# V projection moved from the sa banks to the sb banks with its bias add on the Vector engine, a separate V store stage, and a new stage order for iterations 0 to 2

A Trainium2 kernel in raw Bass, reviewed for correctness before it was run.

## The reference

~~~python
import numpy as np
import jax
import jax.numpy as jnp
def _softmax(x, axis=-1):
    return jax.nn.softmax(x, axis=axis)
def _gelu(x):
    return jax.nn.gelu(x, approximate=True)
def _silu(x):
    return jax.nn.silu(x)
def _sigmoid(x):
    return jax.nn.sigmoid(x)
def _layernorm(x, axis=-1, eps=1e-05):
    m = jnp.mean(x, axis=axis, keepdims=True)
    v = jnp.var(x, axis=axis, keepdims=True)
    return (x - m) / jnp.sqrt(v + eps)
def _scatter_add(tgt, idx, src, axis=0):
    return tgt.at[idx].add(src)
def _segment_sum(src, seg, n):
    return jax.ops.segment_sum(src, seg, n)
kernel_name = 'mk_seq_preln_d1_jaxref_r4_b1bb38'
def setup_inputs(seed: int=0):
    np.random.seed(seed)
    _w = jnp.asarray
    def _L0_attn_setup():
        import jax, jax.numpy as jnp
        import numpy as np
        B, N, D, H = (4, 1024, 256, 16)
        HD = D // H
        MLP = 4 * D
        def _ln(x, w, b):
            m = x.mean(-1, keepdims=True)
            v = x.var(-1, keepdims=True)
            return (x - m) / jnp.sqrt(v + 1e-05) * w + b
        key = jax.random.key(seed)
        ks = jax.random.split(key, 12)
        s = 1.0 / np.sqrt(D)
        sm = 1.0 / np.sqrt(MLP)
        return {'q_x': jax.random.normal(ks[0], (B, N, D), jnp.float32), 'ln1_w': jnp.ones((D,), jnp.float32), 'ln1_b': jnp.zeros((D,), jnp.float32), 'wq': jax.random.normal(ks[1], (D, D), jnp.float32) * s, 'bq': jnp.zeros((D,), jnp.float32), 'wk': jax.random.normal(ks[2], (D, D), jnp.float32) * s, 'bk': jnp.zeros((D,), jnp.float32), 'wv': jax.random.normal(ks[3], (D, D), jnp.float32) * s, 'bv': jnp.zeros((D,), jnp.float32), 'wo': jax.random.normal(ks[4], (D, D), jnp.float32) * s, 'bo': jnp.zeros((D,), jnp.float32), 'ln2_w': jnp.ones((D,), jnp.float32), 'ln2_b': jnp.zeros((D,), jnp.float32), 'fc_w': jax.random.normal(ks[5], (D, MLP), jnp.float32) * s, 'fc_b': jnp.zeros((MLP,), jnp.float32), 'proj_w': jax.random.normal(ks[6], (MLP, D), jnp.float32) * sm, 'proj_b': jnp.zeros((D,), jnp.float32)}
    _L0_attn_in = _L0_attn_setup()
    def _L0_ffn_setup():
        import jax, jax.numpy as jnp
        import numpy as np
        NEG_INF = -1e+30
        K = 2
        key = jax.random.key(seed)
        ks = jax.random.split(key, 5)
        B, S, D, O, E = (8, 512, 256, 256, 8)
        scale = 1.0 / np.sqrt(D)
        return {'x': jax.random.normal(ks[0], (B, S, D), dtype=jnp.float32), 'gate_w': jax.random.normal(ks[1], (E, D), dtype=jnp.float32) * scale, 'gate_b': jnp.zeros((E,), dtype=jnp.float32), 'expert_w': jax.random.normal(ks[2], (E, O, D), dtype=jnp.float32) * scale, 'expert_b': jnp.zeros((E, O), dtype=jnp.float32)}
    _L0_ffn_in = _L0_ffn_setup()
    _d = {'L0_attn_q_x': _L0_attn_in['q_x'], 'L0_attn_ln1_w': _L0_attn_in['ln1_w'], 'L0_attn_ln1_b': _L0_attn_in['ln1_b'], 'L0_attn_wq': _L0_attn_in['wq'], 'L0_attn_bq': _L0_attn_in['bq'], 'L0_attn_wk': _L0_attn_in['wk'], 'L0_attn_bk': _L0_attn_in['bk'], 'L0_attn_wv': _L0_attn_in['wv'], 'L0_attn_bv': _L0_attn_in['bv'], 'L0_attn_wo': _L0_attn_in['wo'], 'L0_attn_bo': _L0_attn_in['bo'], 'L0_attn_ln2_w': _L0_attn_in['ln2_w'], 'L0_attn_ln2_b': _L0_attn_in['ln2_b'], 'L0_attn_fc_w': _L0_attn_in['fc_w'], 'L0_attn_fc_b': _L0_attn_in['fc_b'], 'L0_attn_proj_w': _L0_attn_in['proj_w'], 'L0_attn_proj_b': _L0_attn_in['proj_b'], 'L0_ffn_gate_w': _L0_ffn_in['gate_w'], 'L0_ffn_gate_b': _L0_ffn_in['gate_b'], 'L0_ffn_expert_w': _L0_ffn_in['expert_w'], 'L0_ffn_expert_b': _L0_ffn_in['expert_b']}
    _x0 = _d['L0_attn_q_x']
    _d['L0_attn_q_x'] = jax.random.normal(jax.random.fold_in(jax.random.key(seed), 1), (4, 2048, 256), dtype=_x0.dtype)
    del _x0
    return _d
def reference(L0_attn_q_x, L0_attn_ln1_w, L0_attn_ln1_b, L0_attn_wq, L0_attn_bq, L0_attn_wk, L0_attn_bk, L0_attn_wv, L0_attn_bv, L0_attn_wo, L0_attn_bo, L0_attn_ln2_w, L0_attn_ln2_b, L0_attn_fc_w, L0_attn_fc_b, L0_attn_proj_w, L0_attn_proj_b, L0_ffn_gate_w, L0_ffn_gate_b, L0_ffn_expert_w, L0_ffn_expert_b):
    def _L0_attn_ref(q_x, ln1_w, ln1_b, wq, bq, wk, bk, wv, bv, wo, bo, ln2_w, ln2_b, fc_w, fc_b, proj_w, proj_b):
        import jax, jax.numpy as jnp
        import numpy as np
        B, N, D, H = (4, 1024, 256, 16)
        HD = D // H
        MLP = 4 * D
        def _ln(x, w, b):
            m = x.mean(-1, keepdims=True)
            v = x.var(-1, keepdims=True)
            return (x - m) / jnp.sqrt(v + 1e-05) * w + b
        b, n, c = q_x.shape
        xn = _ln(q_x, ln1_w, ln1_b)
        q = (xn @ wq + bq).reshape(b, n, H, HD).transpose(0, 2, 1, 3)
        k = (xn @ wk + bk).reshape(b, n, H, HD).transpose(0, 2, 1, 3)
        v = (xn @ wv + bv).reshape(b, n, H, HD).transpose(0, 2, 1, 3)
        fq = jax.nn.elu(q) + 1.0
        fk = jax.nn.elu(k) + 1.0
        kv = jnp.einsum('bhnd,bhne->bnde', fk, v)
        qkv = jnp.einsum('bhnd,bnde->bhne', fq, kv)
        k_sum = fk.sum(axis=1)
        qk = jnp.einsum('bhnd,bnd->bhn', fq, k_sum)
        attn = qkv / (qk[..., None] + 1e-06)
        attn = attn.transpose(0, 2, 1, 3).reshape(b, n, c)
        attn = attn @ wo + bo
        x = q_x + attn
        h = _ln(x, ln2_w, ln2_b)
        h = jax.nn.gelu(h @ fc_w + fc_b, approximate=False)
        return x + (h @ proj_w + proj_b)
    def _L0_ffn_ref(x, gate_w, gate_b, expert_w, expert_b):
        import jax, jax.numpy as jnp
        import numpy as np
        NEG_INF = -1e+30
        K = 2
        pooled = x.mean(axis=1)
        logits = pooled @ gate_w.T + gate_b
        topk_vals, _ = jax.lax.top_k(logits, K)
        min_topk = topk_vals[:, -1:]
        masked = jnp.where(logits < min_topk, -jnp.inf, logits)
        gates = jax.nn.softmax(masked, axis=-1)
        expert_out = jax.nn.gelu(jnp.einsum('bsd,eod->beso', x, expert_w) + expert_b[None, :, None, :], approximate=False)
        return jnp.einsum('be,beso->bso', gates, expert_out)
    x = L0_attn_q_x
    x = x + _L0_attn_ref(_layernorm(x, axis=-1), L0_attn_ln1_w, L0_attn_ln1_b, L0_attn_wq, L0_attn_bq, L0_attn_wk, L0_attn_bk, L0_attn_wv, L0_attn_bv, L0_attn_wo, L0_attn_bo, L0_attn_ln2_w, L0_attn_ln2_b, L0_attn_fc_w, L0_attn_fc_b, L0_attn_proj_w, L0_attn_proj_b)
    x = x + _L0_ffn_ref(_layernorm(x, axis=-1), L0_ffn_gate_w, L0_ffn_gate_b, L0_ffn_expert_w, L0_ffn_expert_b)
    return x
_drawn_inputs = setup_inputs
def setup_inputs(seed=0):
    import zlib
    import numpy as np
    out = dict(_drawn_inputs(seed))
    spreads = {'L0_attn_ln1_w': (1.0, 0.2),
     'L0_attn_ln1_b': (0.0, 0.672),
     'L0_attn_bq': (0.0, 0.8),
     'L0_attn_bk': (0.0, 0.8),
     'L0_attn_bv': (0.0, 0.591),
     'L0_attn_bo': (0.0, 0.1),
     'L0_attn_ln2_w': (1.0, 0.2),
     'L0_attn_ln2_b': (0.0, 0.1),
     'L0_attn_fc_b': (0.0, 0.1),
     'L0_attn_proj_b': (0.0, 0.1),
     'L0_ffn_gate_b': (0.0, 0.1),
     'L0_ffn_expert_b': (0.0, 0.35)}
    factors = {'L0_attn_wq': 3.303}
    for name, (base, spread) in spreads.items():
        noise = np.random.default_rng([zlib.crc32(name.encode()), seed]).standard_normal(out[name].shape)
        drawn = base * np.exp(spread * noise) if base else spread * noise
        out[name] = jnp.asarray(drawn.astype(out[name].dtype))
    for name, factor in factors.items():
        out[name] = (out[name] * factor).astype(out[name].dtype)
    return out
~~~

## The kernel before

This version passed the check below.

Parts that the change does not touch are left out, as marked.

~~~python
import numpy as np
from contextlib import ExitStack
import concourse.bass as bass
from concourse import mybir
BATCH, SEQ, D = 4, 2048, 256
H, HD = 16, 16
MLP = 4 * D
E = 8
TOP = 2
P = 128
NC = D // P
NM = MLP // P
T = 512
SUB = T // P
TILES = BATCH * SEQ // T
PER_BATCH = SEQ // T
RING = 4
XRING = 4
X2RING = 1
VRING = 2
SLOTS = 4
NQ = 4
QT = T // NQ
HALF = QT // 2
TB = 2
TA = 2 * TB
BLOCK = TA * H
KG = HALF // (2 * TA)
ROUNDS = 4
TERMS = ((0, 0), (1, 0), (0, 1))
EPS = 1e-5
DEN_EPS = 1e-6
LAG = {"L": 0, "DS": 0, "D1": 0, "X": 0, "DV": 0, "DQ": 0, "DK": 0, "K0": 1, "K1": 1, "VL": 1, "B0": 1, "B8": 1,
       "Y": 2, "YB": 2, "NS0": 2, "NL0": 2, "NS1": 2, "NL1": 2, "N0": 2, "N": 2, "A2": 2, "R": 2, "SA": 2, "H": 2, "J7": 3, "JA": 3, "XS": 4, "J2": 4, "Z": 4, "E": 4,
       "XL": 7, "F1": 7, "F3": 7, "F4": 7, "FX": 7, "F2": 7}
TAIL = ["DV", "DQ", "DK", "A2", "F1", "R", "B0", "F3", "F4", "SA", "H", "B8", "FX", "F2"]
HEAD_TAIL = ["XL", "E", "X", "J7", "JA", "YB", "G", "N", *TAIL]
FULL_TAIL = ["XL", "X", "J7", "JA", "YB", "E", "N", *TAIL]
MERGED = ["L", "XS", "M1", "J2", "Y", "NS0", "M2", "NL0", "K0", "DS", "Z", "M3", "NS1", "D1", "M4", "NL1", "VL", "N0", "K1"]
EARLY = ["L", "M1", "Y", "NS0", "M2", "NL0", "K0", "DS", "M3", "NS1", "D1", "M4", "NL1", "VL", "N0", "K1", "X", "J7", "JA", "YB",
         "N", "DV", "DQ", "A2", "R", "DK", "SA", "B0", "B8", "H"]
def experts(t):
    return [f"F1:{t}", f"F3:{t}", f"F4:{t}", f"FX:{t}"]
def iterations():
    yield 0, ["WV", "DS:0", "L:1", "D1", "X", "DV", "DS:1", "DQ", "L:2", "D1:1", "DK"]
    yield 1, ["X", "K0", "WS", "VL", "DV", "DQ", "DS:2", "DK", "D1:2", "B0", "B8", "K1"]
    yield 2, ["K0", "Y", "B1", "NS0", "X", "DV", "B2", "NL0", "DQ", "B3", "NS1", "NL1", "VL", "N0", "K1",
              "DK", "YB", "N", "A2", "R", "SA", "B0", "B8", "H"]
    yield 3, EARLY
    for i in range(4, 7):
        yield i, [
            s for t in EARLY for s in {"L": ["L", "XS"], "Y": ["J2", "Y"], "M3": ["Z", "M3"], "YB": ["YB", "E"]}.get(t, [t])]
    for i in range(7, TILES):
        yield i, MERGED + (HEAD_TAIL if i % PER_BATCH == PER_BATCH - 1 else FULL_TAIL)
    yield 16, ["XS", "M1", "J2", "Y", "NS0", "M2", "NL0", "K0", "Z", "M3", "NS1", "M4", "NL1", "VL", "N0", "K1", "XL",
               "J7", "JA", "YB", "E", "N", "F1", "F3", "F4", "A2", "R", "SA", "B0", "B8", "H", "FX", "F2"]
    yield 17, ["XS", "M1", "J2", "Y", "NS0", "M2", "NL0", "Z", "M3", "NS1", "M4", "NL1", "N0", "XL",
               "J7", "JA", "YB", "E", "N", "F1", "F3", "F4", "A2", "R", "SA", "H", "FX", "F2"]
    yield 18, ["XS", "C1", "J2", "C2", "Z", "C3", "C4", "XL:11", "J7", "JA", "E", "XS:15", "J2:15", "F1:11", "Z:15", "F3:11",
               "F4:11", "FX:11", "E:15", "F2:11", "G:15", "XL:12"]
# ... lines 61 to 64 left out
def of_round(r):
    return "BC" if r[0] == "M" else r[0], int(r[1]) - 1
def rounds(name):
    out = {}
    for r in range(ROUNDS):
        c, b = {
            "pw_full0": (1, 0), "pw_free0": (1, 0), "pw_full1": (1, 0), "pw_free1": (1, 0), "rest_ready": (2, 0),
            "sa_full0": (0, r % 2 == 0), "sa_free0": (0, r % 2 == 0), "sa_full1": (0, r % 2 == 0), "sa_free1": (0, r % 2 == 0),
            "sc_full": (0, r == 1), "sc_free": (0, r == 1),
        }[name]
        out.update({f"B{r + 1}": int(b), f"C{r + 1}": int(c), f"M{r + 1}": int(b) + int(c)})
    return out
INC = {
    "sa_full0": {"X": 1, "DV": 1, "DK": 1, **rounds("sa_full0")}, "sa_free0": {"X": 1, "DV": 1, "DK": 1, **rounds("sa_free0")},
    "sa_full1": {"X": 1, "DV": 1, "DK": 1, **rounds("sa_full1")}, "sa_free1": {"X": 1, "DV": 1, "DK": 1, **rounds("sa_free1")},
    "sb_full0": {"E": 1, "A2": 1}, "sb_free0": {"E": 1, "A2": 1}, "sb_full1": {"E": 1, "A2": 1}, "sb_free1": {"E": 1, "A2": 1},
    "pw_full0": {"WV": 1, "WS": 1, "DQ": 1, "F1": 1, "H": 1, "G": 1, **rounds("pw_full0")},
    "pw_free0": {"WV": 1, "WS": 1, "DQ": 1, "F1": 1, "H": 1, "G": 1, **rounds("pw_free0")},
    "pw_full1": {"DQ": 1, "F1": 1, "H": 1, **rounds("pw_full1")},
    "pw_free1": {"DQ": 1, "F1": 1, "H": 1, **rounds("pw_free1")},
    "sc_full": {"B8": 1, **rounds("sc_full")}, "sc_free": {"B8": 1, **rounds("sc_free")},
    "pj_full0": {"J7": 1, "F3": 1, "F2": 1}, "pj_free0": {"JA": 1, "F3": 1, "F2": 1},
    "pj_full1": {"J7": 1, "F3": 1, "F2": 1}, "pj_free1": {"JA": 1, "F3": 1, "F2": 1},
    "x_in": {"L": 16},
    "x2_out": {"XS": 16}, "x2_in": {"XL": 16},
    "var_ready": {"DS": 1, "A2": 1}, "rstd_ready": {"DS": 1, "A2": 1},
    "varz_ready": {"J2": 1}, "rstdz_ready": {"J2": 1},
    "xhat_ready": {"D1": 1},
    "f_ready": {"DQ": NC, "DK": NC},
    "q_out": {"DQ": 32}, "k_out": {"DK": 32}, "v_out": {"DV": 16 * 2 * SUB},
    "kq_in0": {"K0": 32 * NQ}, "kq_in1": {"K1": 32 * NQ}, "v_in": {"VL": 32 * TA},
    "nd_out": {"NS0": 16, "NS1": 16}, "num_in0": {"NL0": 48}, "num_in1": {"NL1": 48},
    "attnT_ready": {"N": 1},
    "y_ready": {"Y": 1}, "yb_ready": {"YB": 1}, "s_ready": {"P": 1, "SA": 1},
    "h_ready": {"R": 1}, "rest_ready": rounds("rest_ready"), "h_round": {"H": NC},
    "z_ready": {"Z": 1},
    "bv_ready": {"WV": 1}, "v_ready": {"DV": 2}, "pool_ready": {"G": 1}, "logit_ready": {"G": 1}, "gexp_ready": {"G": 1}, "gate_ready": {"G": 1},
    "acc_ready": {"P": 1, "F1": 2, "F4": 2},
    "out_stored": {"P": 16, "F2": 16},
    "dve_chain": {"N0": 2, "N": 3, "DS": 2, "A2": 2, "J2": 2, "G": 13},
    "xw_in": {"P": 16, "FX": 32 * E}, "x_mm": {"P": 1, "FX": 2 * E}, "x_ge": {"P": 1, "FX": 2 * E},
    "x_sum": {"P": 1, "FX": 2 * E},
    "choice_ready": {"G": 1}, "chosen_in": {"P": 16, "G": 64},
    "pool_chain": {"YB": 1},
}
PARTS = {"DQ": (0, NC), "DK": (NC, 2 * NC)}
class Place:
    def __init__(self, name, i, base, names):
        self.stage, _, t = name.partition(":")
# ... lines 114 to 125 left out
def build(nc, x, wqkv, wo, fcw, pjw, gw, ew, eb, cols, rows, ident_d, mask_d, out):
    f32 = mybir.dt.float32
    f32r = mybir.dt.float32r
    ALU = mybir.AluOpType
    ACT = mybir.ActivationFunctionType
    AX = mybir.AxisListType.X
    ctx = ExitStack()
    with ctx:
        def sb(name, shape, dt=f32):
            return ctx.enter_context(nc.sbuf_tensor(name, shape, dt))
        def sem(name):
            return ctx.enter_context(nc.semaphore(name))
# ... lines 138 to 144 left out
        NCOL = 4 * NC + 3 * NC + NM
# ... lines 146 to 204 left out
        choice_i = ctx.enter_context(nc.sbuf_tensor("choice_i", [P, 4], mybir.dt.int32))
        ps = ctx.enter_context(nc.psum_tensor("ps", [P, NQ, 512], f32))
        sa, sb2 = [ps[:, n] for n in range(2)], [ps[:, 2 + n] for n in range(2)]
        pw = [ctx.enter_context(nc.psum_tensor(f"pw{n}", [P, 512], f32))[:, :] for n in range(2)]
        pj = [ctx.enter_context(nc.psum_tensor(f"pj{n}", [P, 512], f32)) for n in range(2)]
        qk_dram = [nc.dram_tensor(f"scratch_{n}", (2, 4 * NQ, D, HALF // 2), f32, kind="Internal").ap() for n in "qk"]
        x2_dram = nc.dram_tensor("scratch_x2", (TILES, P, SUB, D), f32, kind="Internal").ap()
        v_dram = nc.dram_tensor("scratch_v", (VRING, T, D), f32, kind="Internal").ap()
        nd_dram = nc.dram_tensor("scratch_nd", (NQ, 2 * HD, H, QT), f32, kind="Internal").ap()
        S = {name: sem(name) for name in INC}
# ... lines 215 to 233 left out
        def _(sp):
# ... lines 235 to 242 left out
            def run(p):
                at = p.at
                if p.stage == "L":
                    for u in range(2):
                        wait(f"pj_free{u}", at(f"pj_free{u}"))
                    sp.dma_start(x_sb[:, p.t % XRING], x_t[p.t]).then_inc(S["x_in"], 16)
                if p.stage == "XS":
                    for u in range(2):
                        wait(f"pj_free{u}", at(f"pj_free{u}"))
                    sp.dma_start(x2_dram[p.t], x2_sb[:, p.t % X2RING]).then_inc(S["x2_out"], 16)
                if p.stage == "XL":
                    wait("x2_out", at("x2_out"))
                    wait("out_stored", at("out_stored"))
                    sp.dma_start(out_sb[:, :, :], x2_dram[p.t]).then_inc(S["x2_in"], 16)
                if p.stage == "DV":
                    wait("v_in", at("v_in", -INC["v_in"]["VL"]))
                    dst = v_dram[p.t % VRING].rearrange("(s b k g) d -> s b g k d", s=SUB, b=2, k=KG)
                    for s in range(SUB):
                        wait("v_ready", at("v_ready", s // 2 + 1))
                        for b in range(2):
                            sp.dma_start(dst[s, b], feat_v[P // 2 * b:P // 2 * (b + 1), s]).then_inc(S["v_out"], 16)
                if p.stage in ("DQ", "DK"):
                    for n, c in ((0, "q"),) if p.stage == "DQ" else ((1, "k"),):
                        for m in range(NC):
                            wait("f_ready", at("f_ready", m + 1))
                            sp.dma_start(qk_dram[n][p.t % 2].rearrange("u (c p) t -> c p u t", p=P)[m],
                                         fqk[:, NC * n + m].rearrange("p (u t) -> p u t", t=HALF // 2)
                                         ).then_inc(S[f"{c}_out"], 16)
                if p.stage == "VL":
                    wait("v_out", at("v_out"))
                    for v in range(2):
                        wait(f"sa_full{v}", at(f"sa_full{v}"))
                    if p.t == 0:
                        sp.wait_ge(const_done, 2)
# ... lines 277 to 280 left out
                if p.stage in ("K0", "K1"):
# ... lines 282 to 285 left out
                    for n, dst in ((0, qd), (1, kd)):
                        src = qk_dram[n][p.t % 2].rearrange("(j b v) (d h) t -> j b d v (h t)", b=2, v=2, h=H)
                        for j in range(NQ):
                            sp.dma_start(dst[32 * j:32 * j + HD, half].rearrange("p (v x) -> p v x", v=2), src[j, half]).then_inc(S[f"kq_in{half}"], 16)
                if p.stage in ("NS0", "NS1", "NL0", "NL1"):
                    half = int(p.stage[2])
                    part = slice(HALF * half, HALF * (half + 1))
                if p.stage in ("NS0", "NS1"):
                    for u in range(2):
                        wait(f"sa_free{u}", at(f"sa_free{u}"))
                    sp.dma_start(nd_dram.rearrange("j e h t -> (j e) h t")[:, :, part], ot[:, :, part]).then_inc(S["nd_out"], 16)
                if p.stage in ("NL0", "NL1"):
                    wait("attnT_ready", at("attnT_ready"))
                    wait("nd_out", at("nd_out"))
                    for c, dst in ((0, num[:, 0]), (1, num[:, 1]), (2, den)):
                        src = nd_dram[:, P // H * c:P // H * (c + 1)].rearrange("j e h t -> (e h) j t")
                        sp.dma_start(dst.rearrange("p (j t) -> p j t", j=NQ)[:, :, part], src[:, :, part]).then_inc(S[f"num_in{half}"], 16)
                if p.stage == "FX":
                    wait("choice_ready", at("choice_ready"))
# ... lines 305 to 320 left out
        def _(pool):
            wait = waiter(pool)
            nc.gpsimd.memset(mhalf[:, :], -0.5).then_inc(const_done, 1)
            nc.gpsimd.memset(vb[:, :, :], 1.0).then_inc(const_done, 1)
            nc.gpsimd.memset(held_act[:, :], 0.0).then_inc(const_done, 1)
            nc.gpsimd.memset(zero[:, :], 0.0).then_inc(const_done, 1)
            for j in range(NQ):
                nc.gpsimd.memset(den_eps[32 * j:32 * (j + 1)], DEN_EPS).then_inc(const_done, 1)
                pool.wait_ge(const_done, 5 + 2 * j)
                nc.gpsimd.memset(den_eps[32 * j:32 * j + HD], 0.0).then_inc(const_done, 1)
            pool.wait_ge(const_done, 4 + 2 * NQ)
            pool.wait_ge(w_in[3], 16)
# ... lines 333 to 335 left out
            for name in ("x_mm", "x_ge", "x_sum"):
                pool.sem_inc(S[name], 1)
            pool.sem_inc(S["xw_in"], 16)
            pool.sem_inc(S["chosen_in"], 16)
            def rows_of(lo):
                return row[:, lo:lo + D].unsqueeze(1).broadcast_to([P, SUB, D])
            def run(p):
                at = p.at
                if p.stage == "DS":
                    wait("var_ready", at("var_ready", 1))
                    nc.gpsimd.tensor_tensor(rs1[:, p.t % RING], var2[:, :, :],
                                            mhalf[:, :].rearrange("p (a s) -> p a s", a=2), ALU.pow).then_inc(S["rstd_ready"], 1)
                if p.stage == "DV":
                    wait("pw_free0", INC["pw_free0"]["WV"])
                    for u in range(2):
                        wait(f"sa_free{u}", at(f"sa_free{u}", 1))
                        half = feat_v[:, 2 * u:2 * u + 2]
                        nc.gpsimd.tensor_tensor(half, half, bv[:, :].unsqueeze(1).broadcast_to([P, 2, D]),
                                                ALU.add).then_inc(S["v_ready"], 1)
                if p.stage == "YB":
                    wait("y_ready", at("y_ready"))
                    for u in range(2):
                        wait(f"pj_free{u}", at(f"pj_free{u}"))
                    nc.gpsimd.tensor_tensor(x1[:, :, :], x1[:, :, :], rows_of(0), ALU.add).then_inc(S["yb_ready"], 1)
                    slot = x_sb[:, p.t % XRING]
                    nc.gpsimd.tensor_tensor(slot, slot, rows_of(D), ALU.add).then_inc(S["pool_chain"], 1)
                if p.stage == "A2":
                    wait("var_ready", at("var_ready", 1))
                    nc.gpsimd.tensor_tensor(rs[:, :], var2[:, 0], mhalf[:, 0:SUB], ALU.pow).then_inc(S["rstd_ready"], 1)
                if p.stage == "SA":
                    slot = x_sb[:, p.t % XRING]
                    wait("h_ready", at("h_ready"))
                    wait("acc_ready", at("acc_ready"))
                    wait("pool_chain", at("pool_chain"))
                    pool.sem_inc(held, 1)
                    nc.gpsimd.tensor_tensor(slot, slot, x1[:, :, :], ALU.add).then_inc(S["s_ready"], 1)
                if p.stage == "J2":
                    wait("varz_ready", at("varz_ready", 1))
                    nc.gpsimd.tensor_tensor(rsz[:, :], varz[:, :], mhalf[:, 0:SUB], ALU.pow).then_inc(S["rstdz_ready"], 1)
            walk(run)
        @block.scalar
        def _(act):
            wait = waiter(act)
            act.wait_ge(w_in[1], 16)
            act.wait_ge(const_done, 4 + 2 * NQ)
            def run(p):
                at = p.at
                if p.stage == "X":
                    wait("rest_ready", at("rest_ready"))
                    wait("acc_ready", at("acc_ready"))
                    for c in range(NC):
                        wait(f"sa_full{c}", at(f"sa_full{c}", 1))
                        nc.scalar.activation(xhT[:, c], sa[c], ACT.Identity, scale=ln1w[:, c:c + 1],
                                             bias=ln1b[:, c:c + 1]).then_inc(S[f"sa_free{c}"], 1)
                if p.stage == "DV":
                    nc.scalar.activation(held_act[:, 1:2], held_act[:, 0:1], ACT.Exp)
                    wait("acc_ready", at("acc_ready"))
                    wait("v_out", at("v_out"))
                    for u in range(2):
                        wait(f"sa_full{u}", at(f"sa_full{u}", 1))
                        nc.scalar.activation(feat_v[:, 2 * u:2 * u + 2].rearrange("p s d -> p (s d)"), sa[u],
                                             ACT.Identity).then_inc(S[f"sa_free{u}"], 1)
                if p.stage in ("DQ", "DK"):
                    for j in range(*PARTS[p.stage]):
                        bank, full = qk_bank(j)
                        wait(full, at(full, 1))
                        wait("f_ready", at("f_ready", j % NC - 1))
                        nc.scalar.activation(expb[:, j % 2], bank[:, :], ACT.Exp, bias=b_qkv[:, j:j + 1])
                        nc.scalar.activation(relub[:, j % 2], bank[:, :], ACT.Relu,
                                             bias=b_qkv[:, j:j + 1]).then_inc(S[full.replace("full", "free")], 1)
                if p.stage == "H":
                    for c in range(NC):
                        wait(f"pw_full{c}", at(f"pw_full{c}", 1))
                        nc.scalar.activation(hT[:, 0, c], pw[c][:, :], ACT.Identity).then_inc(S["h_round"], 1)
                if p.stage[0] in "BCM" and p.stage not in ("B0", "B8"):
                    parts, r = of_round(p.stage)
                    for u in range(2):
                        if "C" in parts:
                            m = 2 * r + u
                            wait(f"pw_full{u}", at(f"pw_full{u}", 1))
                            if m == 0:
                                wait("acc_ready", at("acc_ready"))
                            wait("rest_ready", at("rest_ready", u - 1 if r else 0))
                            nc.scalar.activation(gelub[:, u], pw[u], ACT.Gelu, bias=b_fc[:, m:m + 1])
                            nc.scalar.activation(hidden[:, m % SLOTS, 0], pw[u], ACT.Gelu,
                                                 bias=b_fc[:, m:m + 1]).then_inc(S[f"pw_free{u}"], 1)
                        if "B" in parts and r % 2 == 0 and u == int(r == 0):
                            dst = ot[:, :, :].rearrange("p h (b v a k) -> p b v k h a", b=2, v=2, k=KG)
                            for v in range(2):
                                wait(f"sa_full{v}", at(f"sa_full{v}", 1))
                                src = sa[v].rearrange("p (k h a) -> p k h a", k=KG, h=H)
                                nc.scalar.activation(dst[:, r // 2, v], src, ACT.Identity,
                                                     bias=den_eps[:, :]).then_inc(S[f"sa_free{v}"], 1)
                if p.stage == "E":
                    for c in range(NC):
                        wait(f"sb_full{c}", at(f"sb_full{c}", 1))
                        nc.scalar.activation(zT[:, p.t % RING, c], sb2[c], ACT.Identity,
                                             accum_out=pooled[:, c, bass.ds(p.t % RING, 1)]).then_inc(S[f"sb_free{c}"], 1)
                if p.stage == "G":
                    wait("logit_ready", at("logit_ready", 1))
                    nc.scalar.activation(g8[:, EXP], g8[:, SHIFTED], ACT.Exp).then_inc(S["gexp_ready"], 1)
                    wait("acc_ready", at("acc_ready"))
                    wait("x_sum", at("x_sum"))
                    wait("choice_ready", at("choice_ready", 1))
# ... lines 440 to 444 left out
                if p.stage in ("F1", "F3"):
# ... lines 446 to 448 left out
                    if e == 0:
                        wait("v_out", at("v_out"))
                    wait("chosen_in", at("chosen_in"))
                    wait("acc_ready", at("acc_ready", -NC * e))
                    for m in range(NC):
                        name, bank = (("pw", pw[m]), ("pj", pj[m][:, :]))[e]
# ... lines 455 to 457 left out
                if p.stage == "FX":
                    more = more_chosen(act)
                    with act.If(more > 0):
                        wait("acc_ready", at("acc_ready"))
                        wait("v_out", at("v_out"))
                        with act.Fori(0, E) as e:
                            for m in range(NC):
# ... lines 465 to 471 left out
        def _(dve):
            wait = waiter(dve)
            def run(p):
# ... lines 475 to 502 left out
                if p.stage == "DS":
# ... lines 504 to 508 left out
                    nc.vector.tensor_scalar(var2[:, 0], mv[:, :, 1], 1.0 + EPS, EPS * EPS, ALU.mult, ALU.add)
                    nc.vector.tensor_scalar(var2[:, 1], mv[:, :, 1], EPS, None, ALU.add).then_inc(S["var_ready"], 1)
                if p.stage == "D1":
                    wait("rstd_ready", at("rstd_ready"))
                    transposed("sa_full0", "sa_full1")
                    normed(xhat, x_sb[:, slot], lambda s: m1[:, s, 0:1], lambda s: r1[:, 0, s:s + 1]).then_inc(S["xhat_ready"], 1)
                if p.stage == "WV":
                    dve.wait_ge(w_in[1], 16)
                    for c in range(NC):
                        last = nc.vector.tensor_copy(pb128[:, c], b_qkv[:, 2 * NC + c:2 * NC + c + 1].broadcast_to([P, P]))
                    last.then_inc(S["bv_ready"], 1)
                    wait("pw_full0", at("pw_full0", 1))
                    nc.vector.tensor_copy(bv[:, :], pw[0][:, 0:D]).then_inc(S["pw_free0"], 1)
                if p.stage == "WS":
                    dve.wait_ge(w_in[1], 16)
                    wait("pw_full0", at("pw_full0", 1))
                    nc.vector.tensor_tensor(b_fc, b_fc, pw[0][:, 0:NM], ALU.add).then_inc(S["pw_free0"], 1)
                    for c in range(NC):
                        last = nc.vector.tensor_scalar(w_fc32[:, c], w_fc32[:, c], ln2w[:, c:c + 1], None, ALU.mult)
                    last.then_inc(fold_done, 1)
                    dve.wait_ge(fold_done, 1)
                    dve.wait_ge(w_in[3], 16)
                    dve.wait_ge(w_in[4], 16)
                    dve.wait_ge(w_in[6], 16)
                    dve.wait_ge(w_in[7], 16)
                    for n, (w, w32) in enumerate(((w_o, w_o32), (w_fc, w_fc32), (w_pj, w_pj32))):
# ... lines 535 to 537 left out
                if p.stage in ("DQ", "DK"):
                    c = p.stage[1].lower()
                    wait(f"{c}_out", at(f"{c}_out"))
                    for j in range(*PARTS[p.stage]):
# ... lines 542 to 544 left out
                        nc.vector.scalar_tensor_tensor(fqk[:, j], expb[:, j % 2], 1.0, relub[:, j % 2],
                                                       ALU.min, ALU.add).then_inc(S["f_ready"], 1)
                def masked():
                    wait("sc_full", at("sc_full", 1))
# ... lines 549 to 565 left out
                if p.stage == "H":
                    for c in range(NC):
                        wait("h_round", at("h_round", c + 1))
                        nc.vector.tensor_tensor(hT[:, 1, c], pw[c][:, :], hT[:, 0, c].bitcast(f32),
                                                ALU.subtract).then_inc(S[f"pw_free{c}"], 1)
                def divided(half):
                    def part(tile):
                        return tile.rearrange("p c (j b t) -> p c j b t", j=NQ, b=2)[:, :, :, half]
                    d = part(nd[:, NC:NC + 1])[:, 0]
                    wait(f"num_in{half}", at(f"num_in{half}"))
                    link(nc.vector.reciprocal(d, d))
                    for c in range(NC):
# ... lines 578 to 590 left out
                if p.stage == "A2":
                    wait("yb_ready", at("yb_ready"))
                    for u in range(2):
                        wait(f"sb_full{u}", at(f"sb_full{u}", 1))
                        o = x1[:, 2 * u:2 * u + 2].rearrange("p s d -> p (s d)")
                        nc.vector.tensor_tensor(o, o, sb2[u], ALU.add).then_inc(S[f"sb_free{u}"], 1)
                    for u in range(2):
                        wait(f"sb_free{u}", at(f"sb_free{u}", 1))
                    stats(x1, mv)
                    nc.vector.tensor_scalar(var2[:, 0], mv[:, :, 1], EPS, None, ALU.add).then_inc(S["var_ready"], 1)
                if p.stage == "R":
                    wait("rstd_ready", at("rstd_ready"))
                    normed(hn, x1, lambda s: mv[:, s, 0:1], lambda s: rs[:, s:s + 1]).then_inc(S["h_ready"], 1)
                if p.stage == "JA":
# ... lines 605 to 608 left out
                    for u in range(2):
                        wait(f"pj_full{u}", at(f"pj_full{u}"))
                        nc.vector.tensor_tensor(x2[:, 2 * u:2 * u + 2], pj[u][:, :].rearrange("p (s d) -> p s d", d=D),
                                                x_sb[:, p.t % XRING, 2 * u:2 * u + 2], ALU.add).then_inc(S[f"pj_free{u}"], 1)
                if p.stage == "J2":
                    x2 = x2_sb[:, p.t % X2RING]
                    for u in range(2):
                        wait(f"pj_free{u}", at(f"pj_free{u}"))
                    stats(x2, mvz)
                    nc.vector.tensor_scalar(varz[:, :], mvz[:, :, 1], EPS, None, ALU.add).then_inc(S["varz_ready"], 1)
                if p.stage == "Z":
                    x2 = x2_sb[:, p.t % X2RING]
# ... lines 621 to 623 left out
                if p.stage == "G":
# ... lines 625 to 646 left out
                    nc.vector.tensor_copy(choice_i[:, 0:3], choice[:, 0:3]).then_inc(S["choice_ready"], 1)
                    wait("gexp_ready", at("gexp_ready", 1))
                    link(nc.vector.tensor_tensor(g8[:, EXP], g8[:, EXP], g8[:, CHOSEN], ALU.mult))
                    link(nc.vector.reduce_sum(gs[:, 2:3], g8[:, EXP], AX))
# ... lines 651 to 657 left out
                    link(last)
                    nc.vector.reduce_sum(gtop[:, :], g8[:, ONE:ONE + TOP], AX).then_inc(S["gate_ready"], 1)
                if p.stage == "F1":
                    wait("gate_ready", at("gate_ready"))
                    for u in range(2):
                        wait(f"pj_full{u}", at(f"pj_full{u}", int(p.sum_pending)))
                    for m in range(NC):
                        wait(f"pw_free{m}", at(f"pw_free{m}", 1))
                        nc.vector.tensor_scalar(acc[:, m], ge[:, m], gtop[:, 0:1], None, ALU.mult).then_inc(S["acc_ready"], 1)
                if p.stage == "F4":
                    for m in range(NC):
                        wait(f"pj_free{m}", at(f"pj_free{m}"))
                        wait("acc_ready", at("acc_ready", m))
                        nc.vector.scalar_tensor_tensor(acc[:, m], ge3[:, m], gtop[:, 1:2], acc[:, m],
                                                       ALU.mult, ALU.add).then_inc(S["acc_ready"], 1)
                if p.stage == "FX":
                    more = more_chosen(dve)
                    with dve.If(more > 0):
                        with dve.Fori(0, E) as e:
                            for m in range(NC):
                                dve.wait_ge(S["x_ge"], at("x_ge", 2 * e + m + 1))
                                nc.vector.scalar_tensor_tensor(acc[:, m], ge[:, m], g8[:, REST, bass.ds(e, 1)], acc[:, m],
                                                               ALU.mult, ALU.add).then_inc(S["x_sum"], 1)
                    with dve.Else():
                        dve.sem_inc(S["x_sum"], 2 * E)
                if p.stage == "F2":
                    wait("x2_in", at("x2_in"))
                    for u in range(2):
                        wait(f"pj_full{u}", at(f"pj_full{u}", 1))
                        o = out_sb[:, 2 * u:2 * u + 2]
                        nc.vector.tensor_tensor(o, pj[u][:, :].rearrange("p (s d) -> p s d", d=D), o,
                                                ALU.add).then_inc(S[f"pj_free{u}"], 1)
            walk(run)
        @block.tensor
        def _(pe):
# ... lines 693 to 696 left out
            def run(p):
                at = p.at
                def empty(name, *more):
                    for c in range(2):
                        wait(f"{name}_free{c}", at(f"{name}_free{c}", *more))
# ... lines 702 to 714 left out
                if p.stage == "WS":
                    for n in range(5, 9):
                        pe.wait_ge(w_in[n], 16)
                    wait("pw_free0", at("pw_free0"))
                    for n in range(NM):
                        for c in range(NC):
# ... lines 721 to 723 left out
                if p.stage == "WV":
                    wait("bv_ready", at("bv_ready", 1))
                    for c in range(NC):
                        last = nc.tensor.matmul(pw[0][:, P * c:P * (c + 1)], pb128[:, c], ident[:, :], start=True, stop=True)
                    last.then_inc(S["pw_full0"], 1)
                if p.stage == "X":
                    wait("xhat_ready", at("xhat_ready"))
                    transposes("sa", sa, xhat)
                    features_copied[:] = [at(f"sa_free{c}", 1) for c in range(NC)]
                if p.stage in ("DV", "DQ", "DK"):
                    if p.t == 0 and p.stage == "DV":
                        pe.wait_ge(w_in[2], 16)
                    for c in range(NC):
                        wait(f"sa_free{c}", features_copied[c])
                if p.stage == "DV":
                    for u in range(2):
                        wait(f"sa_free{u}", at(f"sa_free{u}"))
                        for s in range(2):
                            for c in range(NC):
                                last = nc.tensor.matmul(sa[u][:, D * s:D * (s + 1)], xhT[:, c, P * (2 * u + s):P * (2 * u + s + 1)], w_qkv[:, 2, c],
                                                        start=(c == 0), stop=(c == NC - 1))
                        last.then_inc(S[f"sa_full{u}"], 1)
                if p.stage in PARTS:
                    for j in range(*PARTS[p.stage]):
                        bank, full = qk_bank(j)
                        free = full.replace("full", "free")
                        wait(free, at(free))
                        for c in range(NC):
                            last = nc.tensor.matmul(bank, w_qkv[:, j // NC, c, P * (j % NC):P * (j % NC + 1)],
                                                    xhT[:, c], start=(c == 0), stop=(c == NC - 1))
                        last.then_inc(S[full], 1)
                def scores(b, part):
                    wait("sc_free", at("sc_free"))
                    for k in range(KG // 2 * part, KG // 2 * (part + 1)):
# ... lines 758 to 765 left out
                def weighted(b):
                    wait("sc_free", at("sc_free"))
                    for k in range(KG):
                        for v in range(2):
# ... lines 770 to 774 left out
                            if k == KG - 1:
                                last.then_inc(S[f"sa_full{v}"], 1)
                def down(m):
                    for u in range(2):
# ... lines 779 to 802 left out
                    wait("kq_in0", at("kq_in0"))
                    empty("sa")
                    empty("sb")
                    scores(0, 0)
                elif p.stage == "B8":
                    scores(0, 1)
                elif p.stage[0] in "BCM" and p.stage not in ("B0", "B8"):
                    parts, r = of_round(p.stage)
                    if "C" in parts:
                        up(2 * r)
                    if "B" in parts and r == 1:
                        empty("sa")
                        wait("kq_in1", at("kq_in1"))
                        scores(1, 0)
                    if "C" in parts and r:
                        wait("rest_ready", at("rest_ready"))
                        down(2 * r - 1)
                    if "B" in parts and r == 1:
                        scores(1, 1)
                    if "B" in parts and r == 2:
                        weighted(1)
                    if "C" in parts:
                        up(2 * r + 1)
                    if "B" in parts and r == 0:
                        empty("sa")
# ... lines 828 to 837 left out
                if p.stage == "A2":
# ... lines 839 to 841 left out
                    for u in range(2):
                        wait(f"sb_free{u}", at(f"sb_free{u}"))
                        for s in range(2):
                            for c in range(NC):
                                lo = P * (2 * u + s)
                                for n, (a, b) in enumerate(TERMS):
                                    last = nc.tensor.matmul(sb2[u][:, D * s:D * (s + 1)], attnT[:, a, c, lo:lo + P],
                                                            w_o[:, b, c], start=(c == 0 and n == 0),
                                                            stop=(c == NC - 1 and n == len(TERMS) - 1))
                        last.then_inc(S[f"sb_full{u}"], 1)
                if p.stage == "H":
                    wait("h_ready", at("h_ready"))
# ... lines 854 to 857 left out
                if p.stage == "G":
                    wait("pool_ready", at("pool_ready", 1))
                    wait("pw_free0", at("pw_free0"))
                    for c in range(NC):
                        last = nc.tensor.matmul(pw[0][:, 0:E], pb128[:, c], w_g[:, c], start=(c == 0), stop=(c == NC - 1))
# ... lines 863 to 882 left out
                if p.stage == "F2":
                    wait("acc_ready", at("acc_ready", -NC if p.sum_pending else 0))
                    for u in range(2):
                        wait(f"pj_free{u}", at(f"pj_free{u}"))
# ... lines 887 to 893 left out
def kernel(**inputs):
# ... lines 895 to 901 left out
    arrays = {
# ... lines 903 to 912 left out
        "rows": np.tile(np.concatenate([get["attn_bo"], get["attn_proj_b"], get["ffn_gate_b"],
# ... lines 914 to 919 left out
    for name, a in arrays.items():
        a = np.ascontiguousarray(a)
        maps[f"in_{name}"] = a
        args.append(nc.dram_tensor(f"in_{name}", a.shape, mybir.dt.from_np(a.dtype), kind="ExternalInput").ap())
    out = nc.dram_tensor("out", (BATCH * SEQ, D), mybir.dt.float32, kind="ExternalOutput").ap()
# ... lines 925 to 928 left out
~~~

## The change

The V projection now accumulates in the two `sb2` banks, and the Vector engine evacuates it and adds `bv` in one `tensor_tensor`. This replaces a ScalarE copy followed by a GpSimd add, so `v_ready` disappears. The DMA store of V becomes its own stage `VS`, which can be placed later than `DV`. The first three iterations are reordered so that the next tile's projections start early and the weight preparation `WS` moves off the path to the first attention tile.

~~~diff
--- before.py
+++ after.py
@@ -29,24 +29,24 @@
 ROUNDS = 4
 TERMS = ((0, 0), (1, 0), (0, 1))
 EPS = 1e-5
 DEN_EPS = 1e-6
-LAG = {"L": 0, "DS": 0, "D1": 0, "X": 0, "DV": 0, "DQ": 0, "DK": 0, "K0": 1, "K1": 1, "VL": 1, "B0": 1, "B8": 1,
+LAG = {"L": 0, "DS": 0, "D1": 0, "X": 0, "DV": 0, "VS": 0, "DQ": 0, "DK": 0, "K0": 1, "K1": 1, "VL": 1, "B0": 1, "B8": 1,
        "Y": 2, "YB": 2, "NS0": 2, "NL0": 2, "NS1": 2, "NL1": 2, "N0": 2, "N": 2, "A2": 2, "R": 2, "SA": 2, "H": 2, "J7": 3, "JA": 3, "XS": 4, "J2": 4, "Z": 4, "E": 4,
        "XL": 7, "F1": 7, "F3": 7, "F4": 7, "FX": 7, "F2": 7}
-TAIL = ["DV", "DQ", "DK", "A2", "F1", "R", "B0", "F3", "F4", "SA", "H", "B8", "FX", "F2"]
+TAIL = ["DV", "VS", "DQ", "DK", "A2", "F1", "R", "B0", "F3", "F4", "SA", "H", "B8", "FX", "F2"]
 HEAD_TAIL = ["XL", "E", "X", "J7", "JA", "YB", "G", "N", *TAIL]
 FULL_TAIL = ["XL", "X", "J7", "JA", "YB", "E", "N", *TAIL]
 MERGED = ["L", "XS", "M1", "J2", "Y", "NS0", "M2", "NL0", "K0", "DS", "Z", "M3", "NS1", "D1", "M4", "NL1", "VL", "N0", "K1"]
 EARLY = ["L", "M1", "Y", "NS0", "M2", "NL0", "K0", "DS", "M3", "NS1", "D1", "M4", "NL1", "VL", "N0", "K1", "X", "J7", "JA", "YB",
-         "N", "DV", "DQ", "A2", "R", "DK", "SA", "B0", "B8", "H"]
+         "N", "DV", "VS", "DQ", "A2", "R", "DK", "SA", "B0", "B8", "H"]
 def experts(t):
     return [f"F1:{t}", f"F3:{t}", f"F4:{t}", f"FX:{t}"]
 def iterations():
-    yield 0, ["WV", "DS:0", "L:1", "D1", "X", "DV", "DS:1", "DQ", "L:2", "D1:1", "DK"]
-    yield 1, ["X", "K0", "WS", "VL", "DV", "DQ", "DS:2", "DK", "D1:2", "B0", "B8", "K1"]
-    yield 2, ["K0", "Y", "B1", "NS0", "X", "DV", "B2", "NL0", "DQ", "B3", "NS1", "NL1", "VL", "N0", "K1",
-              "DK", "YB", "N", "A2", "R", "SA", "B0", "B8", "H"]
+    yield 0, ["WV", "DS:0", "L:1", "D1", "X", "DV", "VS", "DS:1", "DQ", "L:2", "D1:1", "DK"]
+    yield 1, ["X", "K0", "VL", "K1", "DV", "DQ", "DS:2", "VS", "DK", "D1:2", "B0", "B8"]
+    yield 2, ["X", "DV", "Y", "B1", "NS0", "DQ", "B2", "NL0", "WS", "B3", "NS1", "N0", "DK", "K0", "NL1",
+              "VS", "YB", "N", "VL", "B0", "A2", "R", "K1", "SA", "B8", "H"]
     yield 3, EARLY
     for i in range(4, 7):
         yield i, [
             s for t in EARLY for s in {"L": ["L", "XS"], "Y": ["J2", "Y"], "M3": ["Z", "M3"], "YB": ["YB", "E"]}.get(t, [t])]
@@ -74,11 +74,11 @@
         }[name]
         out.update({f"B{r + 1}": int(b), f"C{r + 1}": int(c), f"M{r + 1}": int(b) + int(c)})
     return out
 INC = {
-    "sa_full0": {"X": 1, "DV": 1, "DK": 1, **rounds("sa_full0")}, "sa_free0": {"X": 1, "DV": 1, "DK": 1, **rounds("sa_free0")},
-    "sa_full1": {"X": 1, "DV": 1, "DK": 1, **rounds("sa_full1")}, "sa_free1": {"X": 1, "DV": 1, "DK": 1, **rounds("sa_free1")},
-    "sb_full0": {"E": 1, "A2": 1}, "sb_free0": {"E": 1, "A2": 1}, "sb_full1": {"E": 1, "A2": 1}, "sb_free1": {"E": 1, "A2": 1},
+    "sa_full0": {"X": 1, "DK": 1, **rounds("sa_full0")}, "sa_free0": {"X": 1, "DK": 1, **rounds("sa_free0")},
+    "sa_full1": {"X": 1, "DK": 1, **rounds("sa_full1")}, "sa_free1": {"X": 1, "DK": 1, **rounds("sa_free1")},
+    "sb_full0": {"DV": 1, "E": 1, "A2": 1}, "sb_free0": {"DV": 1, "E": 1, "A2": 1}, "sb_full1": {"DV": 1, "E": 1, "A2": 1}, "sb_free1": {"DV": 1, "E": 1, "A2": 1},
     "pw_full0": {"WV": 1, "WS": 1, "DQ": 1, "F1": 1, "H": 1, "G": 1, **rounds("pw_full0")},
     "pw_free0": {"WV": 1, "WS": 1, "DQ": 1, "F1": 1, "H": 1, "G": 1, **rounds("pw_free0")},
     "pw_full1": {"DQ": 1, "F1": 1, "H": 1, **rounds("pw_full1")},
     "pw_free1": {"DQ": 1, "F1": 1, "H": 1, **rounds("pw_free1")},
@@ -90,16 +90,16 @@
     "var_ready": {"DS": 1, "A2": 1}, "rstd_ready": {"DS": 1, "A2": 1},
     "varz_ready": {"J2": 1}, "rstdz_ready": {"J2": 1},
     "xhat_ready": {"D1": 1},
     "f_ready": {"DQ": NC, "DK": NC},
-    "q_out": {"DQ": 32}, "k_out": {"DK": 32}, "v_out": {"DV": 16 * 2 * SUB},
+    "q_out": {"DQ": 32}, "k_out": {"DK": 32}, "v_out": {"VS": 16 * 2 * SUB},
     "kq_in0": {"K0": 32 * NQ}, "kq_in1": {"K1": 32 * NQ}, "v_in": {"VL": 32 * TA},
     "nd_out": {"NS0": 16, "NS1": 16}, "num_in0": {"NL0": 48}, "num_in1": {"NL1": 48},
     "attnT_ready": {"N": 1},
     "y_ready": {"Y": 1}, "yb_ready": {"YB": 1}, "s_ready": {"P": 1, "SA": 1},
     "h_ready": {"R": 1}, "rest_ready": rounds("rest_ready"), "h_round": {"H": NC},
     "z_ready": {"Z": 1},
-    "bv_ready": {"WV": 1}, "v_ready": {"DV": 2}, "pool_ready": {"G": 1}, "logit_ready": {"G": 1}, "gexp_ready": {"G": 1}, "gate_ready": {"G": 1},
+    "bv_ready": {"WV": 1},  "pool_ready": {"G": 1}, "logit_ready": {"G": 1}, "gexp_ready": {"G": 1}, "gate_ready": {"G": 1},
     "acc_ready": {"P": 1, "F1": 2, "F4": 2},
     "out_stored": {"P": 16, "F2": 16},
     "dve_chain": {"N0": 2, "N": 3, "DS": 2, "A2": 2, "J2": 2, "G": 13},
     "xw_in": {"P": 16, "FX": 32 * E}, "x_mm": {"P": 1, "FX": 2 * E}, "x_ge": {"P": 1, "FX": 2 * E},
@@ -253,13 +253,13 @@
                 if p.stage == "XL":
                     wait("x2_out", at("x2_out"))
                     wait("out_stored", at("out_stored"))
                     sp.dma_start(out_sb[:, :, :], x2_dram[p.t]).then_inc(S["x2_in"], 16)
-                if p.stage == "DV":
+                if p.stage == "VS":
                     wait("v_in", at("v_in", -INC["v_in"]["VL"]))
                     dst = v_dram[p.t % VRING].rearrange("(s b k g) d -> s b g k d", s=SUB, b=2, k=KG)
                     for s in range(SUB):
-                        wait("v_ready", at("v_ready", s // 2 + 1))
+                        wait(f"sb_free{s // 2}", at(f"sb_free{s // 2}"))
                         for b in range(2):
                             sp.dma_start(dst[s, b], feat_v[P // 2 * b:P // 2 * (b + 1), s]).then_inc(S["v_out"], 16)
                 if p.stage in ("DQ", "DK"):
                     for n, c in ((0, "q"),) if p.stage == "DQ" else ((1, "k"),):
@@ -344,15 +344,8 @@
                 if p.stage == "DS":
                     wait("var_ready", at("var_ready", 1))
                     nc.gpsimd.tensor_tensor(rs1[:, p.t % RING], var2[:, :, :],
                                             mhalf[:, :].rearrange("p (a s) -> p a s", a=2), ALU.pow).then_inc(S["rstd_ready"], 1)
-                if p.stage == "DV":
-                    wait("pw_free0", INC["pw_free0"]["WV"])
-                    for u in range(2):
-                        wait(f"sa_free{u}", at(f"sa_free{u}", 1))
-                        half = feat_v[:, 2 * u:2 * u + 2]
-                        nc.gpsimd.tensor_tensor(half, half, bv[:, :].unsqueeze(1).broadcast_to([P, 2, D]),
-                                                ALU.add).then_inc(S["v_ready"], 1)
                 if p.stage == "YB":
                     wait("y_ready", at("y_ready"))
                     for u in range(2):
                         wait(f"pj_free{u}", at(f"pj_free{u}"))
@@ -388,14 +381,8 @@
                         nc.scalar.activation(xhT[:, c], sa[c], ACT.Identity, scale=ln1w[:, c:c + 1],
                                              bias=ln1b[:, c:c + 1]).then_inc(S[f"sa_free{c}"], 1)
                 if p.stage == "DV":
                     nc.scalar.activation(held_act[:, 1:2], held_act[:, 0:1], ACT.Exp)
-                    wait("acc_ready", at("acc_ready"))
-                    wait("v_out", at("v_out"))
-                    for u in range(2):
-                        wait(f"sa_full{u}", at(f"sa_full{u}", 1))
-                        nc.scalar.activation(feat_v[:, 2 * u:2 * u + 2].rearrange("p s d -> p (s d)"), sa[u],
-                                             ACT.Identity).then_inc(S[f"sa_free{u}"], 1)
                 if p.stage in ("DQ", "DK"):
                     for j in range(*PARTS[p.stage]):
                         bank, full = qk_bank(j)
                         wait(full, at(full, 1))
@@ -518,8 +505,16 @@
                         last = nc.vector.tensor_copy(pb128[:, c], b_qkv[:, 2 * NC + c:2 * NC + c + 1].broadcast_to([P, P]))
                     last.then_inc(S["bv_ready"], 1)
                     wait("pw_full0", at("pw_full0", 1))
                     nc.vector.tensor_copy(bv[:, :], pw[0][:, 0:D]).then_inc(S["pw_free0"], 1)
+                if p.stage == "DV":
+                    wait("acc_ready", at("acc_ready"))
+                    wait("v_out", at("v_out"))
+                    for u in range(2):
+                        wait(f"sb_full{u}", at(f"sb_full{u}", 1))
+                        nc.vector.tensor_tensor(feat_v[:, 2 * u:2 * u + 2], sb2[u].rearrange("p (s d) -> p s d", d=D),
+                                                bv[:, :].unsqueeze(1).broadcast_to([P, 2, D]),
+                                                ALU.add).then_inc(S[f"sb_free{u}"], 1)
                 if p.stage == "WS":
                     dve.wait_ge(w_in[1], 16)
                     wait("pw_full0", at("pw_full0", 1))
                     nc.vector.tensor_tensor(b_fc, b_fc, pw[0][:, 0:NM], ALU.add).then_inc(S["pw_free0"], 1)
@@ -736,14 +731,14 @@
                     for c in range(NC):
                         wait(f"sa_free{c}", features_copied[c])
                 if p.stage == "DV":
                     for u in range(2):
-                        wait(f"sa_free{u}", at(f"sa_free{u}"))
+                        wait(f"sb_free{u}", at(f"sb_free{u}"))
                         for s in range(2):
                             for c in range(NC):
-                                last = nc.tensor.matmul(sa[u][:, D * s:D * (s + 1)], xhT[:, c, P * (2 * u + s):P * (2 * u + s + 1)], w_qkv[:, 2, c],
+                                last = nc.tensor.matmul(sb2[u][:, D * s:D * (s + 1)], xhT[:, c, P * (2 * u + s):P * (2 * u + s + 1)], w_qkv[:, 2, c],
                                                         start=(c == 0), stop=(c == NC - 1))
-                        last.then_inc(S[f"sa_full{u}"], 1)
+                        last.then_inc(S[f"sb_full{u}"], 1)
                 if p.stage in PARTS:
                     for j in range(*PARTS[p.stage]):
                         bank, full = qk_bank(j)
                         free = full.replace("full", "free")
@@ -811,8 +806,9 @@
                     if "C" in parts:
                         up(2 * r)
                     if "B" in parts and r == 1:
                         empty("sa")
+                        empty("sb")
                         wait("kq_in1", at("kq_in1"))
                         scores(1, 0)
                     if "C" in parts and r:
                         wait("rest_ready", at("rest_ready"))
~~~

## The check

The check is the build for the chip, then a run in the instruction-level simulator with its race detector on. The run must end, and the outputs must be finite and agree with the reference within bounds. The ways it can end:

A. it passes
B. a data race: two accesses to the same memory (SBUF, PSUM or DRAM) that nothing orders, a PSUM bank conflict among them
C. a semaphore race: a wait that different increments can meet, or an increment or clear that is not ordered with a wait and can change what the wait sees
D. deadlock or hang: instructions wait on each other for ever, whether the build finds the cycle, the simulator stops, or the run times out
E. NaN or inf turns up in an output or on the way
F. wrong values: finite, but they differ from the reference by more than the check allows
G. a read of memory that was never written or still holds another tile's data, or an access out of bounds
H. the build refuses the kernel: no space, an operand or instruction that the hardware rules do not allow, or a check of the builder such as low-precision accumulation
I. the chip stops the program with an error

## The review, before the run

**How ordering works here.** Every engine walks the same stage list. `at(name)` counts the increments of all earlier stages. Any hazard without its own wait is covered only by stage order, so the reordered lists need the closest reading.

**The V path itself.**
- `sb_full{u}`/`sb_free{u}` gain `DV: 1`. PE waits `sb_free{u}`, DVE waits `sb_full{u}` at +1, and DVE increments `sb_free{u}`. Each bank stays strictly serial with E and A2.
- `VS` waits `at(f"sb_free{s // 2}")`. No E or A2 stands between DV and VS in any list, so this means DV's own increment. In iterations 0, 1 and 2 the values are 1, 2 and 3.
- `feat_v` is rewritten only after `wait("v_out", at("v_out"))`. F1's ScalarE wait on `v_out` includes this iteration's VS.
- `bv` is written and read on DVE. The chain `xhat_ready` to PE to `sb_full` orders the two.
- `tensor_tensor` takes one PSUM input and one SBUF input, which is legal. Shapes are [P, 2, 256] on both sides.
- `v_dram` slot 0: VS of t=2 waits `v_in` >= 0, which is nothing. However, SP has already passed NS0, which waits for B1's copies. B1's weighted product consumes VL of t=0, so this is safe.

**Scores and the four `ps` banks.** `ps` is [P, NQ, 512], and `sa` and `sb2` are its four banks. B0 empties both pairs before `scores(0, 0)`. The scores stay there until DVE's `masked()` reads them at B8 and raises `sc_free`. Visible PE waits on `sc_free` are only in `scores` and `weighted`. `sa_free` and `sb_free` do not count the scores.

*Iteration 1 to 2.* The old order was B0, B8, K1, K0, Y, B1, NS0, X, DV. B1's `weighted(0)` waited for `sc_free` before X touched `sa`. The new order is B0, B8, X, DV, Y, B1.
- X waits `xhat_ready` = 3, raised by D1:2, which stands before B8 on DVE.
- Its `sa_free` counts come from X and DK of t=0 and 1. B0 already waited for those.
- PE can therefore transpose into `sa` right after `scores(0, 1)`, while DVE still reads those banks.
- DV has the same gap on `sb2`. Its `sb_free` value of 2 was met before B0.

The added `empty("sb")` at r == 1 protects the later scores from DV. It does not protect the earlier scores from X and DV.

*End of iteration 2.* The order is now B0, A2, R, K1, SA, B8. A2 fills all 512 columns of both `sb2` banks, between the two halves of the scores.
- With one bank per row tile j, A2 destroys `scores(0, 0)` for j = 2 and 3.
- B8 calls `scores(0, 1)` without `empty("sb")`, while DVE may still be adding `sb2` into `x1`.

The Trainium skill's PSUM page says that two engines on one bank and quadrant collide rather than wait.

**`qk_dram` reuse.** DQ of t=2 stores into slot 0, which K1 of t=0 reads. Its SP code waits only `f_ready`. Previously B2, with its `kq_in1` wait, preceded DQ on PE. Now DQ precedes B2, and NS0 proves only that K0 finished. The skill's DMA page says sharing a queue does not order two DMAs. DK still follows B2 and is safe.

**Other checks.**
- `WS` still precedes the first A2 and the first up-projection.
- `pw_full0`/`pw_free0` follow the list order, so their counts stay right.
- K0 and VL after DK only wait for more than they need. No cycle was found.
- Whether the `w_*32` staging buffers share memory with `ot` or `num` is not visible.
- The arithmetic is unchanged apart from the fused bias add.

**Least trusted place:** X and DV directly after B8 in iteration 2, followed by A2 between B0 and B8. Only an `sc_free` wait inside the unseen `transposes` would close the first, and it would not close the second.

Chances: A 7%, B 79%, C 2%, D 3%, E 1%, F 6%, G 1%, H 0.5%, I 0.5%.

Forecast: B

## The result

The version failed with a data race.

~~~text
PsumBankConflict: PSUM bank conflict (core 0): PE WRITE(ps) and the earlier DVE READ(ps) both use PSUM bank 0, partitions 0-31, and nothing orders them: the earlier instruction is DVE instruction #67 and engine PE is only synchronized with DVE instructions through #66. Two engines may not access one 2048-byte PSUM bank within the same 32-partition quadrant at the same time, reads included and whether or not their bytes overlap (here partitions 0-127 on DVE and 0-127 on PE): the bank is one single-ported RAM per partition and the hardware does not arbitrate. On trn2 the NEFF runs to completion and NRT reports TRAINIUM_NC_ERROR_TYPE_PSUM_COLLISION (NRT_EXEC_COMPLETED_WITH_ERR, code 1004), a colliding read can return corrupted data and a colliding Activation or DVE write is mostly dropped; measured for every pairing of a PE write, an Activation read or write and a DVE read or write in one block, clean across quadrants and across banks. Order the two with a semaphore wait, or put them on different banks. (neuron-cc's scheduler fences such pairs, in a pass concourse does not run; Tile serializes the accesses to each PSUM bank.)
Prior Instruction I-4399 : DVE TensorTensor wait:S[sc_full]>=1 out=[dt.float32@am_set:[[2048, 128], [1, 512]]] in=[dt.float32@ps_set:[[2048, 128], [1, 512]], dt.float32@mask_set:[[64, 128], [0, 8], [1, 64]]] op=AluOpType.mult 
Current Instruction I-7849 :  PE Matmult wait:S[sa_free0]>=4 out=[dt.float32@ps_set:[[2048, 128], [1, 128]]] in=[dt.float32@ident_set:[[128, 128], [1, 128]], dt.float32@xhat_set:[[1024, 128], [1, 128]]] start_tensor_calc=True stop_tensor_calc=True is_transpose=True tile_size=(128, 128) tile_position=(0, 0) 
~~~

## The repair

A later version passed the same check. Against the failing version:

~~~diff
--- before.py
+++ after.py
@@ -39,19 +39,19 @@
 MERGED = ["L", "XS", "M1", "J2", "Y", "NS0", "M2", "NL0", "K0", "DS", "Z", "M3", "NS1", "D1", "M4", "NL1", "VL", "N0", "K1"]
 EARLY = ["L", "M1", "Y", "NS0", "M2", "NL0", "K0", "DS", "M3", "NS1", "D1", "M4", "NL1", "VL", "N0", "K1", "X", "J7", "JA", "YB",
          "N", "DV", "VS", "DQ", "A2", "R", "DK", "SA", "B0", "B8", "H"]
 def experts(t):
     return [f"F1:{t}", f"F3:{t}", f"F4:{t}", f"FX:{t}"]
 def iterations():
     yield 0, ["WV", "DS:0", "L:1", "D1", "X", "DV", "VS", "DS:1", "DQ", "L:2", "D1:1", "DK"]
     yield 1, ["X", "K0", "VL", "K1", "DV", "DQ", "DS:2", "VS", "DK", "D1:2", "B0", "B8"]
     yield 2, ["X", "DV", "Y", "B1", "NS0", "DQ", "B2", "NL0", "WS", "B3", "NS1", "N0", "DK", "K0", "NL1",
-              "VS", "YB", "N", "VL", "B0", "A2", "R", "K1", "SA", "B8", "H"]
+              "VS", "YB", "N", "VL", "A2", "R", "K1", "SA", "B0", "B8", "H"]
     yield 3, EARLY
     for i in range(4, 7):
         yield i, [
             s for t in EARLY for s in {"L": ["L", "XS"], "Y": ["J2", "Y"], "M3": ["Z", "M3"], "YB": ["YB", "E"]}.get(t, [t])]
     for i in range(7, TILES):
         yield i, MERGED + (HEAD_TAIL if i % PER_BATCH == PER_BATCH - 1 else FULL_TAIL)
     yield 16, ["XS", "M1", "J2", "Y", "NS0", "M2", "NL0", "K0", "Z", "M3", "NS1", "M4", "NL1", "VL", "N0", "K1", "XL",
                "J7", "JA", "YB", "E", "N", "F1", "F3", "F4", "A2", "R", "SA", "B0", "B8", "H", "FX", "F2"]
     yield 17, ["XS", "M1", "J2", "Y", "NS0", "M2", "NL0", "Z", "M3", "NS1", "M4", "NL1", "N0", "XL",
@@ -717,18 +717,19 @@
                                                     start=(c == 0), stop=(c == NC - 1))
                     last.then_inc(S["pw_full0"], 1)
                 if p.stage == "WV":
                     wait("bv_ready", at("bv_ready", 1))
                     for c in range(NC):
                         last = nc.tensor.matmul(pw[0][:, P * c:P * (c + 1)], pb128[:, c], ident[:, :], start=True, stop=True)
                     last.then_inc(S["pw_full0"], 1)
                 if p.stage == "X":
                     wait("xhat_ready", at("xhat_ready"))
+                    wait("sc_free", at("sc_free"))
                     transposes("sa", sa, xhat)
                     features_copied[:] = [at(f"sa_free{c}", 1) for c in range(NC)]
                 if p.stage in ("DV", "DQ", "DK"):
                     if p.t == 0 and p.stage == "DV":
                         pe.wait_ge(w_in[2], 16)
                     for c in range(NC):
                         wait(f"sa_free{c}", features_copied[c])
                 if p.stage == "DV":
                     for u in range(2):
~~~

## Which parts matter

Each of these was run through the same check:

- only the part of the repair at lines 48 to 48 (from `"VS", "YB", "N", "VL", "B0", "A2", "R", "K1", "SA", "B8", "H"]`) of the failing version: failed with a data race, as before
- only the part of the repair at lines 726 to 726 (from `transposes("sa", sa, xhat)`) of the failing version: failed with a data race ("PsumBankConflict: PSUM bank conflict (core 0): DVE READ(ps) and the earlier PE WRITE(ps) both use PSUM bank 2, partitions 0-31, and nothing orders them: the earlier instruction is PE instruction #405 and engine DVE is only synchronized with PE instructions through #390. Two engines may not access one 2048-byte PSUM bank within the same 32-partition quadrant at the same time, reads included and whether or not their bytes overlap (here partitions 0-63 on PE and 0-127 on DVE): the bank is one single-ported RAM per partition and the hardware does not arbitra")

## Why

**The fault.** The new stage order puts a PE write into PSUM banks that the Vector engine may still be reading. Iteration 1 now ends `"D1:2", "B0", "B8"`, and iteration 2 now begins `"X", "DV", "Y", "B1"`.

On PE, B8 runs `scores(0, 1)`. The next writer of the `sa` banks is X of tile 2, whose transposes go into `sa`. On DVE, B8's `masked()` waits `sc_full` and reads the scores.

The waits of X do not cover that read:

- `xhat_ready` counts D1 of tiles 0, 1 and 2. The last of these stands before B8 on DVE, so it says nothing about B8's reads.
- `sa_free0` gains one from X and one from DK per tile, so tiles 0 and 1 give 4. B0's `empty("sa")` had already waited for those same increments. Scores add nothing to `sa_free`.

**The message.** The printed transpose carries `S[sa_free0]>=4`, which by this count is X of tile 2 in iteration 2. The printed DVE read carries `S[sc_full]>=1`. `sc_full` is raised by B8, B2 and M2, so the value 1 belongs to the B8 of iteration 1. PE is synchronized with DVE only through #66, and the read is #67. This fits D1:2 as the last DVE work that PE knows of, but the numbers are not tied to stages in the output.

In the old list, `"K0", "Y", "B1", "NS0", "X"` put B1 before X. `weighted` waits `sc_free`, so X was ordered behind the masking. The call of `weighted(0)` in B1 is in lines left out.

**A second fault.** Iteration 2 also had `"B0", "A2", "R", "K1", "SA", "B8"`. B8 calls `scores(0, 1)` with no `empty("sb")`, so PE can write `sb2` while DVE adds A2's result from it. The run with only the X wait shows a conflict of this kind: bank 2 is `sb2[0]`, and a PE write on partitions 0-63 fits a score block (`BLOCK` is 64) but not A2's 128 rows. The numbers also fit. If #390 is A2's last matmul for u = 0, then u = 1 takes 12 more, and #405 is the third matmul of the scores.

**The repair.** Two changes are needed, and the runs of parts show that neither is enough alone.

- `wait("sc_free", at("sc_free"))` in X makes PE wait until the masking has released the scores. It also covers DV, which follows X on PE. With the list change alone, the race is as before.
- Moving B0 to after A2, R, K1 and SA restores A2 before B0. B0's `empty("sb")` then counts A2's `sb_free`, and nothing stands between the two halves of the scores. With the X wait alone, the bank 2 conflict appears.

Both add real ordering, so they cure the fault rather than silence the check. The second also stops A2 from writing over scores that were not yet masked. No run shows wrong values from that, because the check stopped at the conflict.

The repair leaves the rest of the change as it was: V in `sb2`, the fused bias add, `VS`, `empty("sb")` at r == 1 and the move of `WS`. The inner loops of `scores` and `masked` are not printed, so the exact matmul behind #405 stays an inference.

## On a chip

Yes, it can do harm. The Trainium skill's PSUM page says that a PE write and a VectorE read in one bank and quadrant at once raise the collision error 1004 and can give the reader wrong data; by the code, both waits of X can already be met when PE finishes the scores. A2 between the two halves of the scores would also overwrite unmasked scores whatever the timing, by the code and the bank layout inferred above (not run).

## The review in hindsight

The review was right. The deciding step was to ask what each wait of X counts: "B0 already waited for those", and `xhat_ready` "stands before B8 on DVE". From that followed "PE can therefore transpose into `sa` right after `scores(0, 1)`, while DVE still reads those banks". The tool printed that pair, with the count of 4.

It also found the second fault, A2 between B0 and B8. It said that an `sc_free` wait would close the first "and it would not close the second". The run with only that wait confirms this.

One suspicion did not hold as a fault that the check sees. The review said of DQ of tile 2 against K1 of tile 0 that "NS0 proves only that K0 finished". The repair leaves that order alone and passes. Some SP lines around K0 and K1 and lines of other engines are left out, and what orders the two is not traced here.

"With one bank per row tile j" was assumed from a loop that is not printed. The bank 2 conflict is consistent with it.

## What to carry to other kernels

When stages are reordered, list for each PSUM bank every reader and writer that the bank's own full/free pair does not count, and find which stage used to order them. Here the scores were released only through `sc_free`, and moving X ahead of B1 left no wait on it between the scores and X. On a semaphore that is never lowered or cleared, a wait for a value that the same engine has already waited for orders nothing new. After one conflict is mended, check the rest of the new order as well: either half of this repair alone still raced.
